# A change to a kernel

A Trainium2 kernel in raw Bass. Each change is traced through the code before it is run; then its result is given, and at the end why.

## The inputs

From the reference program:

~~~python
kernel_name = 'mk_audio_tower_d1_tok_audfeat512_r4_ddf76b'
~~~

The reference program's inputs, by name, type and shape:

~~~text
x: float32 [128, 750, 64]
L0_tok_w_off: float32 [32, 64, 16]
L0_tok_b_off: float32 [32]
L0_tok_w_def: float32 [128, 64, 16]
L0_tok_b_def: float32 [128]
L0_tok_cls_token: float32 [1, 1, 128]
L0_attn_Wq: float32 [128, 128]
L0_attn_Wk: float32 [128, 128]
L0_attn_Wv: float32 [128, 128]
L0_attn_W1: float32 [16, 256]
L0_attn_b1: float32 [16]
L0_attn_W2: float32 [1, 16]
L0_attn_b2: float32 [1]
L0_ffn_gate_w: float32 [8, 128]
L0_ffn_w1: float32 [8, 128, 128]
L0_ffn_b1: float32 [8, 128]
L0_ffn_w2: float32 [8, 128, 128]
L0_ffn_b2: float32 [8, 128]
L0_ffn_sw1: float32 [128, 128]
L0_ffn_sb1: float32 [128]
L0_ffn_sw2: float32 [128, 128]
L0_ffn_sb2: float32 [128]
~~~

## The kernel

This version passes the check below. Parts that the changes do not touch are left out, as marked.

~~~python
import concourse.bass as bass
from concourse import mybir
from contextlib import ExitStack
B, L, C = 128, 750, 64
K = 16
W = L // K
D = 128
S = W + 1
NB = 8
GB = 6
UNITS = B // NB
FULLER = (0, 4, 8, 12)
LP = 768
WP = LP // K
NG = 4
BP = NB // 2
GP = GB // 2
WG = WP // 16
NBLK = BP * WG
GBLK = GP * WG
XCOLS = 32 * NBLK
GCOLS = 32 * GBLK
TOK = GCOLS + 2 * W
COLS = NB * S
# ... lines 25 to 30 stand in the diff
RN = COLS // RT
OBLK = -(-COLS // 32)
OLAST = COLS - 32 * (OBLK - 1)
QG = 6
QH = 4 * QG
EPS = 1e-5
# ... lines 37 to 51 stand in the diff
    "tensor": {"n0": 2, "m0": 1},
    "vector": {"n0": 2, "g0": -1, "n1": 2, "m1": 1, "r7": 0, "g1": -1, "r8": 0, "m2": 1, "g2": -1, "m3": 1, "g3": -1, "m4": 1, "r10": 0, "g4": -1, "r11": 0, "n2": 2, "r12": 0, "r6": 0, "c0": 2, "c1": 2, "c2": 2, "r13": 0},
    "scalar": {"m0": 1, "r6": 0},
    "sync": {"e0": 1, "e1": 1, "e2": 1},
}
ORDER = {
    "tensor": ("gc fs m1 r7 n1 g0 f0 r8 ds m2 r9 f1 m3 n2 g1 r10 m4 f2 n3 d0 g2 m5 m51 f3 n4 m52 d1 r11 n5 f4 g3 "
               "d2 f5 g4 r12 d3 n6 n7 f6 g5 b3 d4 g6 f7 a3 d5 g7 a4 d6 d7 d8 m0 n0").split(),
    "scalar": ("k0 gc fs r7 k1 f0 k2 r9 f1 m3 k3 k4 m41 m4 k5 f2 k6 m5 m51 k7 k8 f3 k9 m52 f4 k10 k11 f5 h0 r12 "
# ... lines 61 to 66 left out
def wait(eng, sem, n):
    if isinstance(n, int) and n <= 0:
        return
    eng.wait_ge(sem, n)
class Chain:
    def __init__(self, eng, sem):
        self.eng, self.sem, self.n = eng, sem, 0
    def __call__(self, ins):
        ins.then_inc(self.sem, 1)
        self.n += 1
        self.eng.wait_ge(self.sem, self.n)
def audio_tower(nc, x, consts, rows, pw, pwx, est, out):
# ... lines 79 to 81 left out
    with ctx:
        def sb(name, shape, dt=fp32):
            return ctx.enter_context(nc.sbuf_tensor(name, shape, dt))
        def sem(name):
            return ctx.enter_context(nc.semaphore(name))
# ... lines 87 to 90 left out
        cs = {name: staged[name] if name in staged else sb("c_" + name, shape) for name, shape in CONSTS}
        ident, center = cs["ident"], cs["center"]
        wof = cs["wof"][:, :].rearrange("p (k o) -> p k o", o=32)
        wdef = cs["wdef"][:, :].rearrange("p (k d) -> p k d", d=D)
        w1e = cs["w1e"][:, :].rearrange("p (e f) -> p e f", f=128)
        w2e = cs["w2e"][:, :].rearrange("p (e f) -> p e f", f=128)
        base = cs["base"][:, :].rearrange("p (t n) -> p t n", n=4)
# ... lines 98 to 100 left out
        b2s = sb("b2s", [72, 128], bf16)
        spread = sb("spread", [128, 128])
        mean1 = sb("mean1", [128, 1])
        tables = sb("tables", [128, 1])
        scoreB = sb("scoreB", [128, 128])
        w1pad = sb("w1pad", [128, 2, 2, 32])
        w2blk = sb("w2blk", [128, 32])
        pe_b = sb("pe_b", [128, S])
        cls_pe = sb("cls_pe", [128, 1])
# ... lines 110 to 118 stand in the diff
        rowb = sb("rowb", [128, GBLK])
        idx = [sb(f"idx{p}", [128, GBLK * 4], i32) for p in range(2)]
        G = [sb(f"G{p}", [128, GBLK * 4, 2 * C]) for p in range(2)]
        VAL = sb("VAL", [128, WG * 4, C])
        VT = sb("VT", [128, KP, GCOLS + 2 * W])
        PXB = [sb(f"PXB{p}", [128, NG * WP * 8]) for p in range(2)]
        WYB = [sb(f"WYB{p}", [128, WP * 8]) for p in range(2)]
        XN = [sb(f"XN{p}", [128, 2, CH * C]) for p in range(2)]
        HT = [sb(f"HT{p}", [128, CH // 2, NG, HW]) for p in range(2)]
# ... lines 128 to 133 left out
        XNE = sb("XNE", [128, 2, CH * C])
        PXE = sb("PXE", [128, NG * WP * 8])
# ... lines 136 to 170 left out
        bank = [ctx.enter_context(nc.psum_tensor(f"bank{i}", [128, 512], fp32)) for i in range(8)]
        bank3b = bank[3][:, :].bitcast(bf16)
        awp = bank[1][:, 384:384 + GBLK * 8].rearrange("p (k s) -> p k s", s=2)
        HCB, LNB = (6, 5), (7, 5)
        def cols(t):
            return bank[t][:, 0:COLS]
        const_in, zeroed, psum_zeroed, setup_psum, setup_mats, dve_consts = (
            sem(n) for n in ("const_in", "zeroed", "psum_zeroed", "setup_psum", "setup_mats", "dve_consts"))
        pwx_out, xnx_in, pxx_in, wyx_in = (sem(n) for n in ("pwx_out", "xnx_in", "pxx_in", "wyx_in"))
        blk_in, lneg_in = sem("blk_in"), sem("lneg_in")
        ident_in, first_in = sem("ident_in"), sem("first_in")
        est_full, est_ready, est_out, est_in = sem("est_full"), sem("est_ready"), sem("est_out"), sem("est_in")
        x_in = [sem(f"x_in{j}") for j in range(BP)]
        gathered = [[sem(f"gathered{p}{j}") for j in range(GP)] for p in range(2)]
        xn_in, px_in, wy_in, out_done = ([sem(f"{n}{p}") for p in range(2)] for n in ("xn_in", "px_in", "wy_in", "out_done"))
        pw_out = sem("pw_out")
# ... lines 187 to 192 stand in the diff
        abs_ready, hat_ready, dense_full, dense_read = (
            sem(n) for n in ("abs_ready", "hat_ready", "dense_full", "dense_read"))
        hc_full, sq_ready, hc_ready, var_full, diag_ready, rstd_full, z_ready = (
            [sem(f"{n}{i}") for i in range(2)] for n in ("hc_full", "sq_ready", "hc_ready", "var_full", "diag_ready", "rstd_full", "z_ready"))
        hqk_full, y_full, y_ready, v_full, v_ready, add_ready, th_ready = (
            sem(n) for n in ("hqk_full", "y_full", "y_ready", "v_full", "v_ready", "add_ready", "th_ready"))
        s_full, sc_ready, exp_ready, p_ready, pt_full, pt_ready, av_full, h1_ready = (
            sem(n) for n in ("s_full", "sc_ready", "exp_ready", "p_ready", "pt_full",
                             "pt_ready", "av_full", "h1_ready"))
        gl_full, lg_ready, gexp_ready, c_ready, ct_full, ct_ready = (
            sem(n) for n in ("gl_full", "lg_ready", "gexp_ready", "c_ready", "ct_full", "ct_ready"))
        up_full, he_ready, cb_full, ge_ready, down_done, yacc_full, h2_ready, outs_ready = (
            sem(n) for n in ("up_full", "he_ready", "cb_full", "ge_ready", "down_done", "yacc_full", "h2_ready",
                             "outs_ready"))
        passed = sem("passed")
        dve_chain, act_chain = sem("dve_chain"), sem("act_chain")
        def load_first(eng, parts):
            for bp in parts:
                src = x[bass.ds(2 * bp, 2), :].rearrange("b (t w g n) -> g w b t n", t=WG, w=16, g=NG)
                for g in range(NG):
                    eng.dma_start(xt[32 * g:32 * g + 32, WG * bp:WG * bp + WG, :], src[g]).then_inc(x_in[bp], 16)
        def fuller_before(u):
            return sum(f < u for f in FULLER)
        def dense_before(u):
            return 2 * u + 2 * fuller_before(u)
        def later(u):
            return WG if u == 0 else 0
        def steps(engine, pieces, first, last):
            for s in range(first, last):
# ... lines 222 to 227 left out
        def _(sp):
            def load_x(m, h):
                u = 2 * m + h
                for bp in range(BP):
                    if not (isinstance(m, int) and u == 0):
                        sp.wait_ge(x_turned, 4 * (u - 1) + bp + 1)
                    src = x[bass.ds(NB * u + 2 * bp, 2), :].rearrange(
                        "b (t w g n) -> g w b t n", t=WG, w=16, g=NG)
                    for g in range(NG):
                        sp.dma_start(xt[32 * g:32 * g + 32, WG * bp:WG * bp + WG, :], src[g]).then_inc(x_in[bp], 16)
            def next_x(m, h):
                if not (isinstance(m, int) and 2 * m + h < 1):
                    load_x(m, h)
# ... lines 241 to 266 stand in the diff
                    wy = pwx[v:v + 1, 0].rearrange("a (g n) -> g a n", g=NG)
                    for g in range(NG):
                        sp.dma_start(WYE[32 * g:32 * g + 32, :], wy[g].broadcast_to([32, WP * 8])).then_inc(wyx_in, 16)
            def load_rows(m, h):
                u = 2 * m + h
                if not (isinstance(m, int) and m == 0):
                    sp.wait_ge(dense_read, dense_before(u - 1))
                sp.dma_start(XN[h][:, :, :], x[bass.ds(NB * u + GB, 2), :].rearrange(
                    "b (p n) -> p b n", p=128)).then_inc(xn_in[h], 16)
                if u in FULLER:
                    v = fuller_before(u)
                    if v:
                        sp.wait_ge(dense_read, dense_before(FULLER[v - 1] + 1))
                    sp.dma_start(XNE[:, :, :], x[NB * u + GB - 2:NB * u + GB, :].rearrange(
                        "b (p n) -> p b n", p=128)).then_inc(xnx_in, 16)
            def write_estimate(a):
                def piece(m, h):
                    u = 2 * m + h
                    sp.wait_ge(est_ready, 2 * u + a + 1)
                    dst = est[bass.ds(u, 1), a].rearrange("u g p k -> p (u g) k")
                    sp.dma_start(dst, EST[0:128:4, a, :].rearrange("p (g k) -> p g k", k=S)).then_inc(est_out, 16)
                return piece
            def read_estimate(m, h):
                u = 2 * m + h
                src = est[bass.ds(u, 1)].rearrange("u a g (j b) k -> (u a g j) (b k)", j=4)
                sp.wait_ge(est_out, 2 * 16 * (u + 1))
                sp.dma_start(SC[:, :, 0:S], src[0:S, 0:COLS].rearrange("q (b k) -> q b k", k=S)).then_inc(est_in, 16)
            def store(m, h):
                u = 2 * m + h
                sp.wait_ge(outs_ready, u + 1)
                dst = out[bass.ds(COLS * u, 32 * (OBLK - 1)), :].rearrange("(k i) (g j) -> g i k j", i=32, g=4)
                end = out[bass.ds(COLS * u + 32 * (OBLK - 1), OLAST), :].rearrange("i (g j) -> g i j", g=4)
                for g in range(4):
                    sp.dma_start(dst[g], OUTS[h][32 * g:32 * g + 32, 0:OBLK - 1, :]).then_inc(out_done[h], 16)
                    sp.dma_start(end[g], OUTS[h][32 * g:32 * g + OLAST, OBLK - 1, :]).then_inc(out_done[h], 16)
            load_first(sp, (0, 2))
            for name, _s in CONSTS[NFIRST:NFIRST + 1]:
                sp.dma_start(cs[name][:, :], consts[name]).then_inc(lneg_in, 16)
# ... lines 305 to 307 left out
            for h in range(2):
                sp.wait_ge(out_done[h], 8 * 16 * UNITS // 2)
        @block.gpsimd
        def _(pool):
            for name, _s in CONSTS[1:NFIRST]:
                pool.dma_start(cs[name][:, :], consts[name]).then_inc(first_in, 16)
            pool.dma_start(ident[:, :], consts["ident"]).then_inc(ident_in, 16)
# ... lines 315 to 323 left out
            def gathers(m, h):
                u = 2 * m + h
                for bp in range(GP - 1 if u in FULLER else GP):
                    if u == 0 and bp == 0:
                        pool.wait_ge(idx_first, 1)
                    else:
                        pool.wait_ge(idx_ready, u + 1)
                    if not (isinstance(m, int) and m == 0):
                        pool.wait_ge(g_free, GP * u - 5 + bp)
                    pool.sem_inc(passed, 1)
                    for k in range(4 * WG):
                        col = 4 * WG * bp + k
                        pool.indirect_dma_start(
                            out=G[h][:, col, :], out_offset=None, in_=x.rearrange("b (l c) -> (b l) c", c=C),
                            in_offset=bass.IndirectOffsetOnAxis(ap=idx[h][:, col:col + 1], axis=0),
                        ).then_inc(gathered[h][bp], 16)
            for u in range(UNITS):
                gathers(u // 2, u % 2)
        @block.scalar
        def _(act):
            chain = Chain(act, act_chain)
            load_first(act, (1, 3))
            def offsets_out(m, h):
# ... lines 347 to 352 stand in the diff
                act.wait_ge(off_first, 1)
                act.activation(off4[:, 0:32 * WG], bank[5][:, 0:32 * WG], ACT.Identity,
                               bias=cs["boff"][:, 0:1]).then_inc(off_first_ready, 1)
# ... lines 356 to 368 stand in the diff
                e = e01[h][:, :, :, :].rearrange("p t n s -> p (t n s)")
                act.activation(e, e, ACT.Relu, bias=1.0, scale=-1.0).then_inc(e_ready, 1)
            def hats(b, half):
                def distances(m, h):
                    u = 2 * m + h
                    if b >= 2 and u not in FULLER:
                        return
                    n = 2 * (dense_before(u) + b) + half
                    src, bb = (PXB[h][:, :], b) if b < 2 else (PXE[:, :], b - 2)
                    if b == 0 and half == 0:
                        act.wait_ge(px_in[h], 16 * (m + 1))
                    if b == 2 and half == 0:
# ... lines 381 to 388 stand in the diff
                    if b >= 2 and u not in FULLER:
                        return
                    act.wait_ge(abs_ready, 3 * (2 * (dense_before(u) + b) + half + 1))
                    rows_ = HT[half][:, :, :, :].rearrange("p c g n -> p (c g n)")
                    act.activation(rows_, rows_, ACT.Relu, bias=1.0, scale=-1.0).then_inc(hat_ready, 1)
                return distances, values
            def squares(ln):
                def piece(m, h):
# ... lines 397 to 400 left out
            def value_rows(m, h):
                u = 2 * m + h
                act.wait_ge(v_full, u + 1)
                wait(act, av_full, u)
                act.activation(V[:, :, :], bank[7][:, :].rearrange("p (b n) -> p b n", n=128), ACT.Copy).then_inc(v_ready, 1)
            def hidden_tanh(u, half):
                act.wait_ge(add_ready, 2 * u + half + 1)
                q0, q1 = (0, QH) if half == 0 else (QH, S)
# ... lines 409 to 418 left out
            def estimates(a):
                def piece(m, h):
                    act.wait_ge(est_full, 2 * (2 * m + h) + a + 1)
                    act.activation(EST[:, a, :], bank[7][:, 0:QG * S], ACT.Copy).then_inc(est_ready, 1)
                return piece
            def m6(m, h):
                act.wait_ge(sc_ready, 2 * m + h + 1)
                for b in range(NB):
                    ins = act.activation(SC[:, b, 0:S], SC[:, b, 0:S], ACT.Exp, bias=smx[:, b:b + 1],
# ... lines 428 to 442 left out
            def shared_hidden(m, h):
                u = 2 * m + h
                act.wait_ge(up_full, 9 * u + 1)
                wait(act, outs_ready, u)
                act.activation(HS[:, 0:COLS], cols(2), ACT.Relu, bias=cs["fb1"][:, E:E + 1]).then_inc(he_ready, 1)
            def hidden(e):
                def piece(m, h):
                    u = 2 * m + h
                    act.wait_ge(up_full, 9 * u + e + 2)
                    wait(act, ge_ready, 8 * u + e - 3)
                    act.activation(HE[e % 4][:, :], cols(2), ACT.Relu, bias=cs["fb1"][:, e:e + 1]).then_inc(he_ready, 1)
# ... lines 454 to 461 left out
            pieces.update({f"{'hkkk'[b]}{4 * max(b - 1, 0) + 2 * half + i}": hats(b, half)[i]
                           for b in range(4) for half in range(2) for i in range(2)})
# ... lines 464 to 466 left out
            for name, _s in CONSTS[NFIRST + 1:]:
                act.dma_start(cs[name][:, :], consts[name]).then_inc(const_in, 16)
# ... lines 469 to 474 left out
            act.activation(scoreB[:, :], bank[2][:, 0:128], ACT.Copy, scale=float(D) ** -0.5).then_inc(setup_mats, 1)
            act.wait_ge(zeroed, 9)
            for qk in range(2):
                for par in range(2):
                    act.activation(w1pad[:, qk, par, H * par:H * par + H], bank[3 + qk][:, 0:H], ACT.Copy).then_inc(setup_mats, 1)
            steps("scalar", pieces, 0, UNITS + 2)
        @block.vector
        def _(dve):
            chain = Chain(dve, dve_chain)
            for b in range(8):
                dve.memset(bank[b][:, :], 0.0).then_inc(psum_zeroed, 1)
            dve.wait_ge(first_in, 16 * (NFIRST - 1))
            chain(dve.tensor_copy(rowb[:, :], cs["rowbase"][:, :]))
            dve.wait_ge(psum_zeroed, 8)
            def turn_x(bp):
                def piece(m, h):
                    u = 2 * m + h
                    dve.wait_ge(x_in[bp], 16 * NG * (u + 1))
                    if bp == 0:
                        wait(dve, off_full, u)
                    dve.transpose(XT[:, :, 96 * bp:96 * bp + 96].rearrange("p q (t i) -> p t q i", i=32),
                                  xt[:, WG * bp:WG * bp + WG, :].rearrange("p t (q i) -> p t q i", i=32)).then_inc(x_turned, 1)
                return piece
            def stage_a(m, h):
                u = 2 * m + h
                dve.wait_ge(ot_full, u + 1)
                wait(dve, nw_abs, u)
# ... lines 502 to 516 stand in the diff
                dve.tensor_tensor(idx[h][:, 4 * a:4 * z].rearrange("p (t n) -> p t n", n=4), rrg,
                                  rowb[:, a:z].unsqueeze(2).broadcast_to([128, z - a, 4]), ALU.add).then_inc(placed, 1)
                wait(dve, e_abs, 2 * u)
                ins = dve.scalar_tensor_tensor(rest[:, a:z, :], rrg, ROUND, pxg, ALU.subtract, ALU.subtract)
                if rested:
                    ins.then_inc(rested, 1)
                else:
                    chain(ins)
            def first_places():
                dve.wait_ge(ot_first, 1)
                dve.transpose(offT[:, 0:WG, :].rearrange("p t r -> p (t r)"), bank[5][:, 0:32 * WG]).then_inc(ot_first_read, 1)
                dve.wait_ge(ot_first_read, 1)
                places(0, 0, WG, idx_first, None)
            def rstd(ln):
                def piece(m, h):
                    dve.wait_ge(var_full[ln], 2 * m + h + 1)
                    chain(dve.tensor_scalar(var[:, :], bank[LNB[ln]][0:RT, COLS:COLS + RN], EPS, None, ALU.add))
                    chain(dve.tensor_scalar(ishift[:, :], var[:, :].bitcast(i32), 1, None, ALU.logical_shift_right))
                    chain(dve.tensor_scalar(ry[:, :].bitcast(i32), ishift[:, :], -1.0, float(0x5F1FFFF9), ALU.mult, ALU.add))
                    chain(dve.scalar_tensor_tensor(nt_[:, :], ry[:, :], -0.703952253, ry[:, :], ALU.mult, ALU.mult))
                    chain(dve.tensor_tensor(nt_[:, :], nt_[:, :], var[:, :], ALU.mult))
                    chain(dve.scalar_tensor_tensor(ry[:, :], nt_[:, :], 1.68191391, ry[:, :], ALU.add, ALU.mult))
                    chain(dve.tensor_tensor(nt_[:, :], ry[:, :], ry[:, :], ALU.mult))
                    chain(dve.tensor_tensor(nt_[:, :], nt_[:, :], var[:, :], ALU.mult))
                    chain(dve.scalar_tensor_tensor(nt_[:, :], nt_[:, :], -10.0 / 3.0, nt_[:, :], ALU.add, ALU.mult))
                    chain(dve.scalar_tensor_tensor(ry[:, :], nt_[:, :], 5.0, ry[:, :], ALU.add, ALU.mult))
                    dve.tensor_tensor(diag[ln][:, :, :], ident[0:RT, 0:RT].unsqueeze(1).broadcast_to([RT, RN, RT]),
                                      ry[:, :].unsqueeze(2).broadcast_to([RT, RN, RT]), ALU.mult).then_inc(diag_ready[ln], 1)
                return piece
            def normalize(ln):
                def piece(m, h):
                    dve.wait_ge(rstd_full[ln], 2 * m + h + 1)
                    dve.wait_ge(hc_ready[ln], 2 * m + h + 1)
                    if ln:
                        dve.tensor_tensor(Z2[h][:, :], HC[1], cols(5), ALU.mult).then_inc(z_ready[1], 1)
                    else:
                        dve.tensor_tensor(Z[:, :, 0:S], HC[0].rearrange("p (b s) -> p b s", b=NB),
                                          cols(7).rearrange("p (b s) -> p b s", b=NB), ALU.mult).then_inc(z_ready[0], 1)
                return piece
            def combine(bp):
                def piece(m, h):
                    u = 2 * m + h
                    if bp == GP - 1 and u in FULLER:
                        return
# ... lines 561 to 567 stand in the diff
                    n = 4 * WG
                    pairs = G[h][:, k0:k0 + n, :].rearrange("p k (s c) -> p k s c", s=2)
                    chain(dve.tensor_tensor(pairs, pairs, awp[:, k0:k0 + n, :].unsqueeze(3).broadcast_to([128, n, 2, C]), ALU.mult))
                    dve.tensor_tensor(VAL[:, :, :], pairs[:, :, 0, :], pairs[:, :, 1, :], ALU.add).then_inc(g_free, 1)
                    dve.wait_ge(g_free, GP * u + bp + 1)
                    if bp == 0:
                        wait(dve, tok_full, u)
                    dve.transpose(VT[:, :, 96 * bp:96 * bp + 96].rearrange("p q (t i) -> p t q i", i=32),
                                  VAL[:, :, :].rearrange("p (t n) (c i) -> p t (n c) i", t=WG, i=32)).then_inc(vt_ready, 1)
                return piece
            def dense_out(b):
                def piece(m, h):
                    u = 2 * m + h
# ... lines 581 to 587 stand in the diff
                        src = WYB[h][:, :]
                    else:
                        dve.wait_ge(wyx_in, 16 * NG * (fuller_before(u) + 1))
# ... lines 591 to 597 stand in the diff
                    if b == 3:
                        dve.wait_ge(dense_read, dense_before(u + 1))
                        dve.sem_inc(g_free, 1)
                        dve.sem_inc(vt_ready, 1)
                return piece
            def b3(m, h):
                dve.wait_ge(tok_full, 2 * m + h + 1)
                got = bank[0][:, 0:GCOLS].rearrange("p (a w i) -> p a i w", a=GP, i=2)
                dst = h0[h][:, 0:GB, 1:S].rearrange("p (a i) w -> p a i w", i=2)
                for a in range(GP):
                    dve.tensor_tensor(dst[:, a], got[:, a, :, 0:W], pe_b[:, 1:S].unsqueeze(1).broadcast_to([128, 2, W]), ALU.add)
                dve.tensor_tensor(h0[h][:, GB:NB, 1:S], bank[0][:, GCOLS:TOK].rearrange("p (b w) -> p b w", b=2),
                                  pe_b[:, 1:S].unsqueeze(1).broadcast_to([128, 2, W]), ALU.add).then_inc(h0_ready, 1)
            def m3(m, h):
                dve.wait_ge(hqk_full, 2 * m + h + 1)
                chain(dve.tensor_scalar(hq[:, :], bank[6][:, 0:S], cs["b1h"][:, 0:1], None, ALU.add))
                pair_sums(0)
            def pair_sums(half):
                q0, q1 = (0, QH) if half == 0 else (QH, S)
                dve.tensor_tensor(TH[:, q0:q1, :], hq[:, q0:q1].unsqueeze(2).broadcast_to([128, q1 - q0, S]),
                                  bank[6][:, S:2 * S].unsqueeze(1).broadcast_to([128, q1 - q0, S]), ALU.add).then_inc(add_ready, 1)
            def m4(m, h):
                pair_sums(1)
            def m6(m, h):
                dve.wait_ge(s_full, 2 * m + h + 1)
                sc = bank[6][0:S, 0:COLS].rearrange("p (b s) -> p b s", b=NB)
                dve.wait_ge(est_in, 16 * (2 * m + h + 1))
                chain(dve.scalar_tensor_tensor(SC[:, :, 0:S], sc, cs["b2col"][0:S, 0:1], SC[:, :, 0:S], ALU.add, ALU.add))
                dve.tensor_reduce(smx[:, :], SC[:, :, 0:S], AX.X, ALU.max, negate=True).then_inc(sc_ready, 1)
            def m7(m, h):
                dve.wait_ge(exp_ready, 2 * m + h + 1)
                chain(dve.reciprocal(sinv[:, :], ssum[:, :]))
                dve.tensor_tensor(SC[:, :, 0:S], SC[:, :, 0:S], sinv[:, :].unsqueeze(2).broadcast_to([S, NB, S]),
                                  ALU.mult).then_inc(p_ready, 1)
            def m8(m, h):
                dve.wait_ge(av_full, 2 * m + h + 1)
                dve.tensor_tensor(h1[h][:, :], cols(5), h0[h][:, :, :].rearrange("p b s -> p (b s)"), ALU.add).then_inc(h1_ready, 1)
            def m12(m, h):
                u = 2 * m + h
                dve.wait_ge(gl_full, u + 1)
                glv = bank[5][0:RT, 0:RN * E].rearrange("p (t e) -> p t e", e=E)
                chain(dve.reduce_max(gmx[:, :], glv, AX.X))
                dve.tensor_tensor(lg[:, :, :], glv, gmx[:, :].unsqueeze(2).broadcast_to([RT, RN, E]),
# ... lines 641 to 649 left out
            def m14(m, h):
# ... lines 651 to 657 left out
                wait(dve, ct_full, 2 * m + h)
# ... lines 659 to 664 left out
            def weighted(e):
                def piece(m, h):
# ... lines 667 to 669 left out
                    wait(dve, down_done, 9 * u + e - (2 if e >= 4 else 3))
                    dve.tensor_tensor(GE[e % 4][:, :], HE[e % 4][:, :], cols(3), ALU.mult).then_inc(ge_ready, 1)
                return piece
            def d8(m, h):
                dve.wait_ge(yacc_full, 2 * m + h + 1)
                dve.scalar_tensor_tensor(h2[:, 0:COLS], cols(4), cs["sb2"][:, 0:1], h1[h][:, :], ALU.add, ALU.add).then_inc(h2_ready, 1)
# ... lines 676 to 694 left out
            dve.tensor_copy(identb[:, :], ident[:, :]).then_inc(dve_consts, 1)
            dve.wait_ge(const_in, 16 * (len(CONSTS) - NFIRST - 1))
            dve.tensor_copy(selb[:, :, :].rearrange("p e n -> p (e n)"), cs["sel"][:, :]).then_inc(dve_consts, 1)
            dve.tensor_scalar(pe_b[:, :], cs["peT"][:, :], cs["bdef"][:, 0:1], None, ALU.add).then_inc(dve_consts, 1)
            dve.tensor_tensor(cls_pe[:, :], cs["cls"][:, :], cs["peT"][:, 0:1], ALU.add).then_inc(dve_consts, 1)
            chain(dve.tensor_copy(b2t[0][:, :], cs["b2rep"][:, :]))
            chain(dve.tensor_tensor(b2r, cs["b2rep"][:, :], b2t[0][:, :], ALU.subtract))
            chain(dve.tensor_copy(b2t[1][:, :], b2r))
            chain(dve.tensor_tensor(b2t[2][:, :], b2r, b2t[1][:, :], ALU.subtract))
            chain(dve.tensor_scalar(b2r, b2t[0][:, :], cs["b2mask"][:, 0:1], None, ALU.mult))
            for i in range(1, 3):
                ins = dve.scalar_tensor_tensor(b2r if i == 1 else b2s[:, :], b2t[i][:, :], cs["b2mask"][:, i:i + 1], b2r,
                                               ALU.mult, ALU.add)
# ... lines 708 to 711 left out
            chain(dve.tensor_scalar(least[:, :], cs["tri"][0:RT, :], -TINY, TINY, ALU.mult, ALU.add))
            for p in range(2):
                chain(dve.tensor_copy(h0[p][:, :, 0:1], cls_pe[:, :].unsqueeze(1).broadcast_to([128, NB, 1])))
# ... lines 715 to 717 left out
        def _(pe):
            def b3(m, h):
                u = 2 * m + h
                if u == 0:
                    pe.wait_ge(const_in, 16 * (len(CONSTS) - NFIRST - 1))
                pe.wait_ge(vt_ready, GP * (u + 1))
                pe.wait_ge(dense_read, dense_before(u + 1))
                for q in range(KP):
                    mm = pe.matmul(bank[0][:, 0:TOK], wdef[:, q, :], VT[:, q, :], start=(q == 0), stop=(q == KP - 1))
                mm.then_inc(tok_full, 1)
# ... lines 728 to 734 stand in the diff
                offsets(bank[0], 32 * later(u), XCOLS).then_inc(off_full, 1)
            def offsets(psum, c, z):
                for r in range(2):
                    for g in range(4):
                        q = 4 * r + g
                        mm = pe.matmul(psum[32 * g:32 * g + 32, c:z], wof[:, q, :], XT[:, q, c:z],
                                       start=(r == 0), stop=(r == 1), skip_group_check=True)
                return mm
            def a4(m, h):
# ... lines 744 to 746 left out
                pe.matmul(bank[0][:, c:XCOLS], cs["selm"][:, :], off4[:, c:XCOLS], start=True, stop=True).then_inc(ot_full, 1)
            def first_places():
                pe.wait_ge(x_turned, 1)
                offsets(bank[5], 0, 32 * WG).then_inc(off_first, 1)
                pe.wait_ge(off_first_ready, 1)
                pe.matmul(bank[5][:, 0:32 * WG], cs["selm"][:, :], off4[:, 0:32 * WG], start=True, stop=True).then_inc(ot_first, 1)
            def dense(b, half):
                def piece(m, h):
                    u = 2 * m + h
                    if b >= 2 and u not in FULLER:
                        return
                    rows_, bb = (XN[h], b) if b < 2 else (XNE, b - 2)
                    if half == 0:
                        if b:
                            pe.wait_ge(dense_read, dense_before(u) + b)
# ... lines 762 to 768 stand in the diff
                            pe.wait_ge(xnx_in, 16 * (fuller_before(u) + 1))
                    pe.wait_ge(hat_ready, 2 * (dense_before(u) + b) + half + 1)
                    for c in range(2):
                        for k in range(CH // 2):
                            ch = CH // 2 * half + k
                            for g in range(NG):
                                mm = pe.matmul(bank[0][32 * g:32 * g + 32, HW * c:HW * c + HW],
                                               rows_[:, bb, C * ch + 32 * c:C * ch + 32 * c + 32], HT[half][:, k, g, :],
# ... lines 777 to 779 left out
            def centered(ln):
                def piece(m, h):
                    u = 2 * m + h
                    if ln:
                        pe.wait_ge(h1_ready, u + 1)
                        src = h1[h][:, :]
                    else:
                        wait(pe, sc_ready, u)
                        pe.wait_ge(h0_ready, u + 1)
                        src = h0[h][:, :, :].rearrange("p b s -> p (b s)")
                    pe.matmul(cols(HCB[ln]), center[:, :], src, start=True, stop=True).then_inc(hc_full[ln], 1)
                return piece
            def variance(ln):
                def piece(m, h):
# ... lines 794 to 796 left out
                    else:
                        wait(pe, est_ready, 2 * u)
                    pe.wait_ge(sq_ready[ln], u + 1)
                    for t in range(RN):
                        mm = pe.matmul(bank[LNB[ln]][0:RT, COLS + t:COLS + t + 1], SQ[ln][:, RT * t:RT * t + RT], mean1[:, :],
# ... lines 802 to 847 left out
            def m7(m, h):
                pe.wait_ge(p_ready, 2 * m + h + 1)
                wait(pe, lg_ready, 2 * m + h)
# ... lines 851 to 867 left out
            def gc(m, h):
                u = 2 * m + h
                pe.wait_ge(c_ready, u + 1)
                wait(pe, ge_ready, 8 * u)
# ... lines 872 to 875 left out
            def up(e):
                def piece(m, h):
                    u = 2 * m + h
                    if e == E:
                        wait(pe, he_ready, 9 * u)
# ... lines 881 to 893 left out
            def down(e):
                def piece(m, h):
                    u = 2 * m + h
                    if e == E:
                        pe.wait_ge(he_ready, 9 * u + 1)
                        wait(pe, h2_ready, u)
# ... lines 900 to 906 left out
            pieces = {"m0": centered(0), "m1": variance(0), "m2": spread_rstd(0), "m3": m3, "m4": values, "m5": m5,
                      "m51": estimate(0), "m52": estimate(1), "r7": m7, "r8": m8, "r9": centered(1), "r10": variance(1),
                      "r11": spread_rstd(1), "r12": m12,
                      "gc": gc, "fs": up(E), "ds": down(E), "d8": d8, "b3": b3, "a3": a3, "a4": a4}
            pieces.update({f"n{2 * b + half}": dense(b, half) for b in range(4) for half in range(2)})
# ... lines 912 to 914 left out
            pe.wait_ge(first_in, 16 * (NFIRST - 1))
# ... lines 916 to 921 left out
            pe.wait_ge(const_in, 16 * (len(CONSTS) - NFIRST - 1))
# ... lines 923 to 925 left out
            pe.matmul(bank[2][:, 0:128], cs["wq"][:, :], cs["wk"][:, :], start=True, stop=True).then_inc(setup_psum, 1)
            pe.matmul(bank[3][:, 0:H], cs["wq"][:, :], cs["w1qT"][:, :], start=True, stop=True).then_inc(setup_psum, 1)
            pe.matmul(bank[4][:, 0:H], cs["wk"][:, :], cs["w1kT"][:, :], start=True, stop=True).then_inc(setup_psum, 1)
            pe.wait_ge(setup_mats, 5)
            steps("tensor", pieces, 0, UNITS + 2)
def kernel(**inputs):
    import numpy as np
    import concourse.bacc as bacc
    from concourse.bass_utils import run_bass_kernel_spmd
    f = np.float32
    a = {n: np.asarray(v) for n, v in inputs.items()}
    p = np.arange(128)
    def taps(w):
        o = w.shape[0]
        return w.reshape(o, 2, 32, NG, 4).transpose(3, 2, 4, 1, 0).reshape(128, KP * o)
    pos = np.arange(S, dtype=f)[:, None]
    div = np.exp(np.arange(0, D, 2, dtype=f) * f(-np.log(10000.0) / D))
    pe = np.zeros((S, D), f)
    pe[:, 0::2] = np.sin(pos * div)
    pe[:, 1::2] = np.cos(pos * div)
    g, i = p // 32, p % 32
# ... lines 947 to 956 stand in the diff
            selm[:, r // 4, 4 * gg + r % 4, gg, r] = 1
    sel = np.zeros((3, 3, E, E, 128), f)
    for e in range(E):
        sel[:, 0, e, e] = 1
    xp = np.zeros((B, LP, C), f)
    xp[:, 0:L] = a["x"]
# ... lines 963 to 969 stand in the diff
        "w1qT": W1[:, :D].T, "w1kT": W1[:, D:].T, "b1h": np.tile(a["L0_attn_b1"], NB)[:, None],
        "gwT": a["L0_ffn_gate_w"].T, "tri": np.broadcast_to(np.tril(np.ones((E, E), f), -1).reshape(1, 64), (128, 64)),
        "w1e": np.concatenate([a["L0_ffn_w1"], a["L0_ffn_sw1"][None]]).transpose(1, 0, 2).reshape(128, 9 * 128),
        "w2e": np.concatenate([a["L0_ffn_w2"], a["L0_ffn_sw2"][None]]).transpose(1, 0, 2).reshape(128, 9 * 128),
        "fb1": np.concatenate([a["L0_ffn_b1"], a["L0_ffn_sb1"][None]]).T, "sel": sel.reshape(72, E * 128),
        "b2col": np.broadcast_to(a["L0_attn_b2"], (128, 1)), "b2rep": np.tile(a["L0_ffn_b2"], (9, 1)),
        "b2mask": np.repeat(np.tile(np.eye(3, dtype=f), (3, 1)), E, 0), "sb2": a["L0_ffn_sb2"][:, None],
        "w2col": a["L0_attn_W2"].T, "x": xp.reshape(B, LP * C),
# ... lines 978 to 980 left out
    for name, v in host.items():
        v = np.ascontiguousarray(v)
# ... lines 983 to 985 left out
    pw = nc.dram_tensor("pw", (UNITS, 2, NG * WP * 8), mybir.dt.float32, kind="Internal").ap()
    est = nc.dram_tensor("est", (UNITS, 2, QG, 32, S), mybir.dt.float32, kind="Internal").ap()
    pwx = nc.dram_tensor("pwx", (len(FULLER), 2, NG * WP * 8), mybir.dt.float32, kind="Internal").ap()
    audio_tower(nc, aps["x"], aps, aps, pw, pwx, est, out)
    r = run_bass_kernel_spmd(nc, [arrays], core_ids=[0])
    return r.results[0]["out_0"].reshape(B, S, D)
~~~

## The check

Each version is built for the chip and then run in the instruction-level simulator with its race detector on. The run must end, and the outputs must be finite and agree with the reference within bounds. A version can fail by a data race, a semaphore race, a deadlock, NaN or inf, wrong values, a read of memory that it has not written, or a refusal by the build. The simulator fills memory that was never written with NaN and refuses most reads of bytes that still belong to an earlier tile.

## Change 1, to the kernel above

~~~diff
--- before.py
+++ after.py
@@ -25,6 +25,7 @@
 KP = K // 2
 CH = LP // 128
 HW = W * NG
+RCOLS = 32 * WG
 H = 16
 E = 8
 RT = 94
@@ -37,15 +38,15 @@
 ROUND = 8388608.0
 TINY = 2.0 ** -126
 CONSTS = [
-    ("ident", [128, 128]), ("wof", [128, KP * 32]), ("selm", [128, 128]), ("base", [128, NBLK * 4]),
-    ("boff", [128, 1]), ("rowbase", [128, GBLK]),
+    ("ident", [128, 128]), ("wof", [128, KP * 32]), ("selm", [128, 128]), ("base", [128, GBLK * 4]),
+    ("boff", [128, 1]), ("rowbase", [128, GBLK]), ("rowadd", [128, RCOLS]),
     ("lneg", [128, CH]), ("wdef", [128, KP * D]), ("bdef", [128, 1]), ("cls", [128, 1]),
     ("peT", [128, S]), ("center", [128, 128]), ("wq", [128, 128]), ("wk", [128, 128]), ("wvT", [128, 128]),
     ("w1qT", [128, H]), ("w1kT", [128, H]), ("b1h", [128, 1]), ("gwT", [128, E]), ("tri", [128, E * E]),
     ("w1e", [128, 9 * 128]), ("w2e", [128, 9 * 128]), ("fb1", [128, 9]), ("sel", [72, E * 128]), ("b2col", [128, 1]),
     ("b2rep", [72, 128]), ("b2mask", [72, 3]), ("sb2", [128, 1]),
 ]
-NFIRST = 6
+NFIRST = 7
 AHEAD = {"m": 0, "e": 0, "r": -1, "f": -2, "g": -2, "d": -2, "c": 1, "b": 1, "n": 1, "h": 2, "k": 1, "a": 3, "p": 3,
          "q": 3, "y": 3, "t": 4, "x": 4}
 SHIFTED = {
@@ -110,9 +111,10 @@
         xt = sb("xt", [128, NBLK, 4 * C])
         XT = sb("XT", [128, KP, XCOLS])
         off4 = sb("off4", [128, XCOLS])
+        rowx, roww = (off4[:, 2 * RCOLS * i:2 * RCOLS * i + 2 * RCOLS].rearrange("p (e c) -> p e c", c=RCOLS) for i in range(2))
         offT = sb("offT", [128, NBLK, 32])
-        px = sb("px", [128, NBLK, 4])
-        nw = [sb(f"nw{p}", [128, NBLK, 4]) for p in range(2)]
+        px = sb("px", [128, GBLK, 4])
+        nw = [sb(f"nw{p}", [128, GBLK, 4]) for p in range(2)]
         rest = sb("rest", [128, GBLK, 4])
         rr = sb("rr", [128, GBLK, 4])
         e01 = [sb(f"e01{p}", [128, GBLK, 4, 2]) for p in range(2)]
@@ -187,6 +189,7 @@
         x_turned, off_full, off_ready, ot_full, ot_read, idx_ready, pw_ready, rest_ready, e_ready = (
             sem(n) for n in ("x_turned", "off_full", "off_ready", "ot_full", "ot_read", "idx_ready", "pw_ready", "rest_ready", "e_ready"))
         nw_abs, e_abs = sem("nw_abs"), sem("e_abs")
+        rowx_ready, roww_abs = sem("rowx_ready"), sem("roww_abs")
         off_first, off_first_ready, ot_first, ot_first_read, idx_first = (
             sem(n) for n in ("off_first", "off_first_ready", "ot_first", "ot_first_read", "idx_first"))
         g_free, vt_ready, tok_full, h0_ready = (sem(n) for n in ("g_free", "vt_ready", "tok_full", "h0_ready"))
@@ -241,26 +244,28 @@
             def write_positions(m, h):
                 u = 2 * m + h
                 sp.wait_ge(pw_ready, u + 1)
-                for r, t in ((1, px[:, GBLK:NBLK, :]), (0, nw[h][:, GBLK:NBLK, :])):
-                    dst = pw[bass.ds(u, 1), r].rearrange("a (g t i n) -> t (a g) i n", g=NG, t=WG, i=32)
-                    for wg in range(WG):
-                        sp.dma_start(dst[wg], t[:, wg, :]).then_inc(pw_out, 16)
+                for r, t in ((1, rowx), (0, roww)):
+                    dst = pw[bass.ds(u, 1), r].rearrange("a (g n c) -> g (a n) c", g=NG, n=4)
+                    for g in range(NG):
+                        q = 32 * g + 4 * r
+                        sp.dma_start(dst[g], t[q:q + 4, 1, :]).then_inc(pw_out, 16)
                 if u in FULLER:
                     v = fuller_before(u)
-                    for r, t in ((1, px[:, GBLK - WG:GBLK, :]), (0, nw[h][:, GBLK - WG:GBLK, :])):
-                        dst = pwx[v:v + 1, r].rearrange("a (g t i n) -> t (a g) i n", g=NG, t=WG, i=32)
-                        for wg in range(WG):
-                            sp.dma_start(dst[wg], t[:, wg, :]).then_inc(pwx_out, 16)
+                    for r, t in ((1, rowx), (0, roww)):
+                        dst = pwx[v:v + 1, r].rearrange("a (g n c) -> g (a n) c", g=NG, n=4)
+                        for g in range(NG):
+                            q = 32 * g + 4 * r
+                            sp.dma_start(dst[g], t[q:q + 4, 0, :]).then_inc(pwx_out, 16)
             def spread_positions(m, h):
                 u = 2 * m + h
-                sp.wait_ge(pw_out, 6 * 16 * (u + 1))
+                sp.wait_ge(pw_out, 8 * 16 * (u + 1))
                 sp.dma_start(PXB[h][:, :], pw[bass.ds(u, 1), 1].broadcast_to([128, NG * WP * 8])).then_inc(px_in[h], 16)
                 wy = pw[bass.ds(u, 1), 0].rearrange("a (g n) -> g a n", g=NG)
                 for g in range(NG):
                     sp.dma_start(WYB[h][32 * g:32 * g + 32, :], wy[g].broadcast_to([32, WP * 8])).then_inc(wy_in[h], 16)
                 if u in FULLER:
                     v = fuller_before(u)
-                    sp.wait_ge(pwx_out, 6 * 16 * (v + 1))
+                    sp.wait_ge(pwx_out, 8 * 16 * (v + 1))
                     if v:
                         sp.wait_ge(dense_read, dense_before(FULLER[v - 1] + 1))
                     sp.dma_start(PXE[:, :], pwx[v:v + 1, 1].broadcast_to([128, NG * WP * 8])).then_inc(pxx_in, 16)
@@ -347,6 +352,8 @@
                 u = 2 * m + h
                 wait(act, ot_full, u)
                 act.wait_ge(off_full, u + 1)
+                wait(act, pw_out, 8 * 16 * u)
+                wait(act, pwx_out, 8 * 16 * fuller_before(u))
                 c = 32 * later(u)
                 act.activation(off4[:, c:XCOLS], bank[0][:, c:XCOLS], ACT.Identity, bias=cs["boff"][:, 0:1]).then_inc(off_ready, 1)
             def first_offsets_out():
@@ -356,13 +363,17 @@
             def row_hats(m, h):
                 u = 2 * m + h
                 act.wait_ge(ot_read, u + 1)
-                if not (isinstance(m, int) and u < 2):
-                    act.wait_ge(pw_out, 6 * 16 * (u - 1))
-                    wait(act, pwx_out, 6 * 16 * fuller_before(u - 1))
-                act.activation(nw[h][:, :, :], offT[:, :, 0:4], ACT.Abs).then_inc(nw_abs, 1)
+                act.activation(nw[h][:, :, :], offT[:, 0:GBLK, 0:4], ACT.Abs).then_inc(nw_abs, 1)
                 act.wait_ge(nw_abs, u + 1)
                 act.wait_ge(rest_ready, u + 1)
-                act.activation(nw[h][:, :, :], nw[h][:, :, :], ACT.Relu, bias=1.0, scale=-1.0).then_inc(pw_ready, 1)
+                act.activation(nw[h][:, :, :], nw[h][:, :, :], ACT.Relu, bias=1.0, scale=-1.0)
+                first = 0 if u in FULLER else 1
+                act.wait_ge(rowx_ready, u + 1)
+                wait(act, pw_out, 8 * 16 * u)
+                wait(act, pwx_out, 8 * 16 * fuller_before(u))
+                act.activation(roww[:, first:2, :], rowx[:, first:2, :], ACT.Abs).then_inc(roww_abs, 1)
+                act.wait_ge(roww_abs, u + 1)
+                act.activation(roww[:, first:2, :], roww[:, first:2, :], ACT.Relu, bias=1.0, scale=-1.0).then_inc(pw_ready, 1)
                 for i in range(2):
                     act.activation(e01[h][:, :, :, i], rest[:, :, :], ACT.Abs, bias=float(i)).then_inc(e_abs, 1)
                 act.wait_ge(e_abs, 2 * u + 2)
@@ -381,8 +392,8 @@
                         act.wait_ge(pxx_in, 16 * (fuller_before(u) + 1))
                     wait(act, dense_full, n - 1)
                     for c in range(CH // 2):
-                        act.activation(HT[half][:, c, :, :].rearrange("p g (w n) -> p g w n", n=4),
-                                       src.rearrange("p (g w i n) -> p i g w n", g=NG, i=2, n=4)[:, bb, :, 0:W, :],
+                        act.activation(HT[half][:, c, :, :].rearrange("p g (n w) -> p g n w", n=4),
+                                       src.rearrange("p (g n w i) -> p i g n w", g=NG, n=4, i=2)[:, bb, :, :, 0:W],
                                        ACT.Abs, bias=cs["lneg"][:, 3 * half + c:3 * half + c + 1]).then_inc(abs_ready, 1)
                 def values(m, h):
                     u = 2 * m + h
@@ -502,15 +513,19 @@
                 a = later(u)
                 dve.transpose(offT[:, a:NBLK, :].rearrange("p t r -> p (t r)"), bank[0][:, 32 * a:XCOLS]).then_inc(ot_read, 1)
                 dve.wait_ge(ot_read, u + 1)
-                wait(dve, pw_out, 6 * 16 * u)
-                wait(dve, pwx_out, 6 * 16 * fuller_before(u))
-                places(u, a, NBLK, idx_ready, rest_ready)
+                first = 0 if u in FULLER else 1
+                wait(dve, pw_out, 8 * 16 * u)
+                wait(dve, pwx_out, 8 * 16 * fuller_before(u))
+                dve.tensor_tensor(rowx[:, first:2, :],
+                                  bank[0][:, XCOLS - RCOLS * (2 - first):XCOLS].rearrange("p (e c) -> p e c", c=RCOLS),
+                                  cs["rowadd"][:, :].unsqueeze(1).broadcast_to([128, 2 - first, RCOLS]),
+                                  ALU.add).then_inc(rowx_ready, 1)
+                places(u, a, GBLK, idx_ready, rest_ready)
                 dve.wait_ge(idx_ready, u + 1)
                 chain(dve.tensor_scalar(rowb[:, :], rowb[:, :], float(NB * LP), None, ALU.add))
             def places(u, a, z, placed, rested):
                 h = u % 2
                 chain(dve.tensor_tensor(px[:, a:z, :], offT[:, a:z, 4:8], base[:, a:z, :], ALU.add))
-                z = min(z, GBLK)
                 pxg, rrg = px[:, a:z, :], rr[:, a:z, :]
                 chain(dve.tensor_scalar(rrg, pxg, -0.5, 0.0, ALU.add, ALU.max))
                 chain(dve.tensor_scalar(rrg, rrg, float(L - 2), ROUND, ALU.min, ALU.add))
@@ -561,7 +576,7 @@
                     if bp == 0:
                         dve.wait_ge(e_ready, u + 1)
                         chain(dve.tensor_tensor(awp.rearrange("p (t n) s -> p t n s", n=4), e01[h][:, :, :, :],
-                                                nw[h][:, 0:GBLK, :].unsqueeze(3).broadcast_to([128, GBLK, 4, 2]), ALU.mult))
+                                                nw[h][:, :, :].unsqueeze(3).broadcast_to([128, GBLK, 4, 2]), ALU.mult))
                     skipped = sum(f <= u and f % 2 == h for f in FULLER) if bp == GP - 1 else 0
                     dve.wait_ge(gathered[h][bp], 16 * 4 * WG * (m + 1 - skipped))
                     k0 = 4 * WG * bp
@@ -581,7 +596,7 @@
                     if b >= 2 and u not in FULLER:
                         return
                     dve.wait_ge(dense_full, 2 * (dense_before(u) + b + 1))
-                    got = bank[0][:, 0:2 * HW].rearrange("p (c w n) -> p c n w", c=2, n=4)
+                    got = bank[0][:, 0:2 * HW].rearrange("p (c n w) -> p c n w", c=2, n=4)
                     if b < 2:
                         dve.wait_ge(wy_in[h], 16 * NG * (m + 1))
                         dst = VT[:, :, GCOLS + W * b:GCOLS + W * b + W].rearrange("p (n c) w -> p c n w", c=2)
@@ -591,7 +606,7 @@
                         dst = VT[:, :, GCOLS - 96:GCOLS].rearrange("p (n c) (w i) -> p c n i w", c=2, i=2)[:, :, :, b - 2, 0:W]
                         src = WYE[:, :]
                     wait(dve, tok_full, u)
-                    wy = src.rearrange("p (w i n) -> p i n w", i=2, n=4)[:, b % 2, :, 0:W]
+                    wy = src.rearrange("p (n w i) -> p i n w", n=4, i=2)[:, b % 2, :, 0:W]
                     for c in range(2):
                         ins = dve.tensor_tensor(dst[:, c], got[:, c], wy, ALU.mult)
                     ins.then_inc(dense_read, 1)
@@ -728,7 +743,7 @@
             def a3(m, h):
                 u = 2 * m + h
                 if isinstance(m, int) and u < 2:
-                    wait(pe, ot_read, u)
+                    wait(pe, rowx_ready, u)
                 else:
                     pe.wait_ge(h0_ready, u - 1)
                 pe.wait_ge(x_turned, 4 * (u + 1))
@@ -762,7 +777,7 @@
                         elif u >= UNITS - 1:
                             pe.wait_ge(h0_ready, u)
                         else:
-                            pe.wait_ge(ot_read, u + 2)
+                            pe.wait_ge(rowx_ready, u + 2)
                         if b < 2:
                             pe.wait_ge(xn_in[h], 16 * (m + 1))
                         else:
@@ -947,10 +962,13 @@
     dydx = np.r_[np.arange(0, 32, 2), np.arange(1, 32, 2)]
     boff = a["L0_tok_b_off"][dydx]
     tap = 4 * g[:, None] + np.arange(4)[None, :]
-    word = (np.arange(NBLK) % WG)[None, :] * 16 + (i // 2)[:, None]
+    word = (np.arange(GBLK) % WG)[None, :] * 16 + (i // 2)[:, None]
     base = (word[:, :, None] * K + tap[:, None, :]).astype(f)
     boff1 = np.concatenate([boff, np.zeros(96, f)])[:, None]
     rowbase = ((np.arange(GBLK) // WG * 2)[None, :] + (i % 2)[:, None]) * LP - ROUND
+    rowadd = np.zeros((NG, 32, RCOLS), f)
+    rowadd[:, 4:8] = (K * (np.arange(RCOLS) // 2))[None, None, :] + 4 * np.arange(NG)[:, None, None] + np.arange(4)[None, :, None]
+    rowadd = rowadd.reshape(128, RCOLS)
     selm = np.zeros((4, 2, K, NG, 32), f)
     for gg in range(NG):
         for r in range(8):
@@ -963,7 +981,7 @@
     W1 = a["L0_attn_W1"]
     host = {
         "ident": np.eye(128, dtype=f), "wof": taps(a["L0_tok_w_off"][dydx]), "selm": selm.reshape(128, 128),
-        "base": base.reshape(128, NBLK * 4), "boff": boff1, "rowbase": rowbase.astype(f),
+        "base": base.reshape(128, GBLK * 4), "boff": boff1, "rowbase": rowbase.astype(f), "rowadd": rowadd,
         "lneg": -(CH * p[:, None] + np.arange(CH)[None, :]).astype(f), "wdef": taps(a["L0_tok_w_def"]),
         "bdef": a["L0_tok_b_def"][:, None], "cls": a["L0_tok_cls_token"].reshape(128, 1), "peT": pe.T,
         "center": (np.eye(128) - 1.0 / D).astype(f), "wq": a["L0_attn_Wq"], "wk": a["L0_attn_Wk"], "wvT": a["L0_attn_Wv"].T,
~~~

### Trace

1. Inventory in diff order.
- Constants: RCOLS = 96. `base` shrinks to GBLK*4, `rowadd` [128, 96] joins the first group, and NFIRST = 7.
- SBUF: `rowx` and `roww` are views of `off4`. `px` and `nw` shrink to 9 blocks.
- Semaphores: `rowx_ready` and `roww_abs` are new.
- SP: `write_positions` stores 4-partition rows. Thresholds become 8*16.
- ACT: `offsets_out` waits for `pw_out` and `pwx_out`. `row_hats` writes `roww`. The hat reads are reordered to (n w).
- DVE: `stage_a` reads bank 0 into `rowx`. `places` loses its `min`. `combine` reads all of `nw`. `dense_out` is reordered.
- PE: `a3` and `dense` wait on `rowx_ready`.
- Host: `word`, `base` and `rowadd`.

2. Constant loads. Pool loads `CONSTS[1:NFIRST]`, now six DMAs, and the waits ask 16*6 = 96. `CONSTS[NFIRST:NFIRST+1]` is index 7, which is `lneg`. `const_in` counts len - 8 on both sides. `rowadd` arrives in `first_in`, which DVE awaits at its start, long before `stage_a`. The host array is (4, 32, 96), and 128 x 96 holds the same elements. Closed.

3. View geometry. XCOLS = 384, so `rowx` is off4[:, 0:192] and `roww` is off4[:, 192:384], each [128, 2, 96]. SBUF growth is 384 - 48 - 48 - 96 = 192 bytes per partition. The total cannot be formed from the printed lines.

4. Does bank 0 hold the positions in the rows that are stored? The old transpose took bank0[32g+r, 32t+i] to offT[32g+i, t, r]. It used r 0..3 for the row weight and 4..7 for px. The new store takes q = 32g + 4r: `rowx` rows 4..7 for r=1 and `roww` rows 0..3 for r=0. Column c of a pair is 32t+i, with word 16t + i//2 = c//2 and batch i%2. `rowadd[:, 4:8]` is 16*(c//2) + 4g + n, equal to the old base word*K + tap. Rows 0..3 get 0, so 1-|y| is kept. Values agree.

5. Pair selection. With first=1 the source is bank0[:, 288:384], pair 3, into `rowx[:, 1]`. With first=0 it is 192:384, pairs 2 and 3. `pwx` stores index 0, pair 2, matching the old GBLK-WG:GBLK. For u=0, `later` is 3 and `a4` starts at column 96, so 192:384 is fully written.

6. DRAM order. A row is 4*4*96 = 1536 = NG*WP*8. It is now (g, n, w, i), with c = 2w+i. PXB is read as `(g n w i)`, cut to 0:46. HT is written (n w), 4*46 = 184 = HW. The matmul streams HT columns unchanged, so bank 0 is (c n w), as `got` now says. WYB gets one g of 384 and reads `(n w i)`. `dst[:, c]` is n, w in both branches, with `b - 2` matching `b % 2` for b=2,3. Shapes and meaning agree.

7. Counts. Each unit issues 2*4 = 8 stores on `pw_out`, 128 per unit, and 8 on `pwx_out` in FULLER units. Every printed threshold uses 8*16. The waits for 128*u name all stores issued so far: unit u's stores need `pw_ready` u+1, which ACT raises only after its waits for u. Other increments cannot fill those counts.

8. `off4` aliasing, unit u. ACT writes off4, PE's `a4` reads it, and DVE waits `ot_full` u+1 before writing `rowx`. So DVE does not overwrite the matmul's operand. Old contents: DVE waits `pw_out` 128*u and the matching `pwx_out`, so the DMAs of `rowx` from u-1 have landed. ACT's read of the old `rowx` preceded its `pw_ready`, hence those stores too. ACT's `roww` write follows `rowx_ready`, therefore `a4`, and repeats the DMA waits.

9. Reverse direction: can `offsets_out(u+1)` overwrite rows still being stored? It waits 128*(u+1), plus `pwx_out` for FULLER units through u. At u=0 that is pw_out 128 and pwx_out 128, since unit 0 is FULLER. Closed. At u=0, `rowx` covers columns 0:96 used by `first_places`, but its matmul precedes `a4` on PE, whose matmuls complete in program order.

10. Bank 0 now has a second DVE reader. PE `a3(1)` waits `rowx_ready` 1. `dense(0)` waits 2. In general dense(v) waits v+2, so unit v+1's read is over. For v=15 no later offsets exist, and dense(14) has already waited for 16. `a3(u)`, u >= 2, waits `h0_ready` u-1. Unit u-2 tokens follow dense(u-2), which waited `rowx_ready` u. That covers unit u-1's read. The collision question closes on these waits.

11. ACT `row_hats` drops the increment from the Relu on `nw`. DVE's `combine` reads `nw` after `e_ready` u+1, attached to a later ACT instruction. The Trainium skill's PSUM page calls ScalarE's queue strict FIFO, and engine-attached updates fire on completion, so the later completion covers the Relu. `roww` Abs then Relu has `roww_abs` between them. For `nw[h]` at u+2, ACT waits `ot_read` u+3. DVE's combine(u) runs in step u-2 (c shifted to 2), before that `stage_a` if it has ahead 3 like `a`. SP no longer reads `nw` or `px`, so the removed DMA waits have nothing left to guard.

12. Is there a cycle? `rowx_ready` for u needs stores of u-1, which need `row_hats(u-1)`. That needs `rest_ready` and `rowx_ready` for u-1, both raised in `stage_a(u-1)`, `rowx_ready` first. Unit 0 needs no store. The new risk is `offsets_out(u)` on ACT waiting for SP, which might sit before `write_positions(u-1)` at an estimate piece. SP's `e0` is shifted to 1, so in step s it wants unit s+1's estimate, while `p` with ahead 3 is unit s+3. If `e0` precedes `p`, `offsets_out(s+4)` in step s+1 must follow ACT's `m51` there. PE has `m51` well before `a3`. The ACT tail and the sync ORDER lie in the omitted lines, but the printed scalar part already lists `m51` and `m52` up to `r12` with no offsets piece. So no cycle appears in what is printed.

13. Operand legality. The DVE add has one PSUM input and one SBUF input, fp32, writing SBUF. The ACT hat input is g, n, w with steps 384, 96, 2, three free dims as before. Stores read 4 partitions through dim 0. `places` with z = GBLK keeps `base`, `px` and `offT` at 9 blocks or a valid slice of 12.

14. Weighing. Layouts, counts and aliases agree. The riskiest new access is ACT's overwrite of `off4` while `rowx` and `roww` are being stored, closed by `wait(act, pw_out, 8 * 16 * u)` and its `pwx_out` twin. What remains is the unseen queue order for that wait and the unseen SBUF total. The forecast is a pass.

Verdict before the run: it passes the check (chance of passing: 84 in 100).

### Result

The version passed the check. It also gave the right result on a Trainium2 chip.

## Why change 1 passed

A near version failed with a data race:

~~~text
PsumBankConflict: PSUM bank conflict (core 0): DVE READ(bank0) and the earlier PE WRITE(bank0) both use PSUM bank 0, partitions 0-31, and nothing orders them: the earlier instruction is PE instruction #40 and engine DVE is only synchronized with PE instructions through #27.
Prior Instruction I-7838 :  PE Matmult out=[dt.float32@bank0_set+184:[[512, 32], [1, 184]]] in=[dt.float32@HT0_set:[[2208, 128], [1, 184]], dt.float32@XN0_set+32:[[768, 128], [1, 32]]] start_tensor_calc=False stop_tensor_calc=False tile_size=(128, 32) tile_position=(0, 0) 
[cut]
~~~

From that version to this one:

~~~diff
--- before.py
+++ after.py
@@ -514,5 +514,4 @@
                 dve.transpose(offT[:, a:NBLK, :].rearrange("p t r -> p (t r)"), bank[0][:, 32 * a:XCOLS]).then_inc(ot_read, 1)
                 dve.wait_ge(ot_read, u + 1)
-                places(u, a, GBLK, idx_ready, rest_ready)
                 first = 0 if u in FULLER else 1
                 wait(dve, pw_out, 8 * 16 * u)
@@ -522,4 +521,5 @@
                                   cs["rowadd"][:, :].unsqueeze(1).broadcast_to([128, 2 - first, RCOLS]),
                                   ALU.add).then_inc(rowx_ready, 1)
+                places(u, a, GBLK, idx_ready, rest_ready)
                 dve.wait_ge(idx_ready, u + 1)
                 chain(dve.tensor_scalar(rowb[:, :], rowb[:, :], float(NB * LP), None, ALU.add))
@@ -744,5 +744,5 @@
                 u = 2 * m + h
                 if isinstance(m, int) and u < 2:
-                    wait(pe, ot_read, u)
+                    wait(pe, rowx_ready, u)
                 else:
                     pe.wait_ge(h0_ready, u - 1)
@@ -778,5 +778,5 @@
                             pe.wait_ge(h0_ready, u)
                         else:
-                            pe.wait_ge(ot_read, u + 2)
+                            pe.wait_ge(rowx_ready, u + 2)
                         if b < 2:
                             pe.wait_ge(xn_in[h], 16 * (m + 1))
~~~

The easiest place to break is bank 0's second DVE reader. `stage_a` first transposes the bank and raises `ot_read`, then reads it again in the add into `rowx`, which raises `rowx_ready`. Only the second count shows that the bank is free.

PE writes the bank next in `dense`, held by `pe.wait_ge(rowx_ready, u + 2)`, and in `a3`, held by `wait(pe, rowx_ready, u)` for u < 2. For u >= 2, `h0_ready` u-1 implies that dense(u-2) has run, and it waited for `rowx_ready` u.

The near version waited for `ot_read` in both places. Its message pairs a DVE READ of bank0 with a PE matmul on `HT0` and `XN0`, which is `dense` half 0. The likely read is the `rowx` add. The transpose had already met dense(0)'s `ot_read` 2, while `places` and the add of unit 1 were still to come. Moving `places` shortens the gap and orders nothing.

The deciding rule is in the message (both use bank 0, partitions 0-31, "nothing orders them"). The PSUM page agrees: two engines on one bank and quadrant at once collide, reads included.

The trace in hindsight. Step 10 decided it: it traced `rowx_ready` through `a3`, `dense` and the `h0_ready` chain, and this is the very hazard that the near version shows. The last step ranked the `off4` overwrite as riskiest instead; its waits hold as well.

Recounted: 192 bytes of growth, 8*16 = 128 per unit, 6*16 = 96, 1536 per row and columns 288:384 all agree. 

Step 12 rested on left-out queue orders and on guessed names for the `e0`, `p` and offsets pieces. Step 11 assumed that `stage_a` runs 3 ahead. Step 3 left the space total open. The pass settles the build, the space and the absence of a deadlock; the chip run gave the right result.

To carry over. When a change adds a second read of a PSUM bank after the read whose semaphore frees it, check that every later TensorE write to that bank is held, directly or through a chain of waits, by the last read's increment or by one on a later compute instruction or drain of the reading engine.
